# A change to a kernel

A Trainium2 kernel in raw Bass. Each change is traced through the code before it is run; then its result is given, and at the end why.

## The inputs

From the reference program:

~~~python
kernel_name = 'mk_seq_preln_d1_jaxref_r4_6215c9'
~~~

The reference program's inputs, by name, type and shape:

~~~text
L0_attn_x: float32 [8, 1024, 256]
L0_attn_in_proj_w: float32 [1024, 256]
L0_attn_conv_w: float32 [512, 512, 4]
L0_attn_conv_b: float32 [512]
L0_attn_dt_w: float32 [512, 512]
L0_attn_dt_b: float32 [512]
L0_attn_A_log: float32 [512, 16]
L0_attn_D: float32 [512]
L0_attn_B_w: float32 [16, 512]
L0_attn_C_w: float32 [16, 512]
L0_attn_out_w: float32 [256, 512]
L0_ffn_gate_w: float32 [8, 256]
L0_ffn_w_gate: float32 [8, 256, 352]
L0_ffn_w_up: float32 [8, 256, 352]
L0_ffn_w_down: float32 [8, 352, 256]
L0_ffn_sw_gate: float32 [256, 352]
L0_ffn_sw_up: float32 [256, 352]
L0_ffn_sw_down: float32 [352, 256]
L0_ffn_shared_gate_w: float32 [1, 256]
~~~

## The kernel

This version passes the check below. Parts that the changes do not touch are left out, as marked.

~~~python
from contextlib import ExitStack
import concourse.bass as bass
from concourse import mybir
F32 = mybir.dt.float32
F32R = mybir.dt.float32r
I32 = mybir.dt.int32
U32 = mybir.dt.uint32
ALU = mybir.AluOpType
ACT = mybir.ActivationFunctionType
AX = mybir.AxisListType
BATCH, SEQ, DM = 8, 1024, 256
DI, NS, TAPS = 512, 16, 4
EXPERTS, HID = 8, 352
TOK = BATCH * SEQ
P = 128
TC = 256
CHUNKS = TOK // TC
PER_SEQ = SEQ // TC
NT = TC // P
KM = DM // P
# ... lines 21 to 25 left out
PICKS = 2
TILE = TC
CAP = TOK + TILE
TILES = TOK * PICKS // TILE + EXPERTS
XG_ROWS = EXPERTS * CAP + TILE
OUT_ROWS = TOK + TILE
HALO = TAPS - 1
NEAR = 4
PIECES = NS // NEAR
THRING = 2 * HB
VRING = 8
# ... lines 37 to 41 left out
ROW = DM + 4
ID_COL, W_COL = DM, DM + 1
LN_EPS, STATE_EPS, DT_MIN, DT_MAX, CLIP = 1e-5, 1e-6, 1e-4, 1.0, 5.0
CLIP_EXP = 0.006737946999085467
EVACS, PROJ_USES, POST_USES = 8, 10, 6
HEAD = 1
class Chunk:
    def __init__(self, pair, par):
        self.pair, self.par = pair, par
        self.index = pair * 2 + par
    def plus(self, n):
        k = self.par + n
        return Chunk(self.pair + k // 2, k % 2)
    def fixed(self):
        return isinstance(self.index, int)
def wait(eng, sem, value):
    if not isinstance(value, int) or value > 0:
        eng.wait_ge(sem, value)
# ... lines 60 to 63 left out
def build(nc, x, wx, wconv, wz, wdt, wbc, wout, conv_b, dt_b, d_skip, a_log, wgate, wgu, wd, out):
# ... lines 65 to 67 left out
    b_scratch = nc.dram_tensor("b_scratch", [2, NS, TC], F32, kind="Internal").ap()
    ctx = ExitStack()
    with ctx:
        def sb(name, shape, dt=F32):
            return ctx.enter_context(nc.sbuf_tensor(name, shape, dt))
        def sem(name):
            return ctx.enter_context(nc.semaphore(name))
        w_gu = sb("w_gu", [P, KM, 2 * HID])
        w_dn = sb("w_dn", [P, HB, DM])
        w_conv = [sb(f"w_conv{i}", [P, TAPS, KM, DI], F32R) for i in range(2)]
# ... lines 78 to 80 left out
        w_out = sb("w_out", [P, KD, DM])
# ... lines 82 to 95 left out
        eps_col = sb("eps_col", [P, 1])
        neg_half = sb("neg_half", [P, NT])
        iota_i = sb("iota_i", [P, EXPERTS], I32)
        iota_f = sb("iota_f", [P, EXPERTS])
        halo_zero = sb("halo_zero", [P, KM, HALO])
        mask = sb("mask", [P, 1])
        x_in = [sb(f"x_in{i}", [P, NT, DM]) for i in range(2)]
        p_st = sb("p_st", [P, NT, 6])
# ... lines 104 to 109 stand in the diff
        dtu = [sb(f"dtu{i}", [P, KD, TC]) for i in range(2)]
        zs = [sb(f"zs{i}", [P, NT, DI]) for i in range(2)]
        c_tok = [sb(f"c_tok{i}", [P, NT, NS]) for i in range(2)]
        acc = [sb(f"acc{i}", [P, NT, DI]) for i in range(2)]
        b_all = [sb(f"b_all{i}", [P, NEAR, TC]) for i in range(2)]
        room = sb("room", [P, VRING + RING + 2, KD, TC])
        v = [room[:, i, :, :] for i in range(VRING)]
        da = [room[:, VRING + i, :, :] for i in range(RING)]
        dt = [room[:, VRING + RING + i, :, :] for i in range(2)]
        aid = [sb(f"aid{i}", [P, DI]) for i in range(2)]
        carry = sb("carry", [P, NS, KD])
        yT = sb("yT", [P, KD, TC])
        x_res = sb("x_res", [P, NT, DM])
        x1 = [sb(f"x1_{i}", [P, NT, DM]) for i in range(2)]
        o_st = sb("o_st", [P, NT, 6])
# ... lines 125 to 130 stand in the diff
        top = sb("top", [P, NT, 8])
        top_i = sb("top_i", [P, NT, 8], U32)
        top_f = sb("top_f", [P, NT, 2])
        r_in = sb("r_in", [P, 2, NT])
        r_exp = sb("r_exp", [P, 2, NT])
        r_den = sb("r_den", [P, 2, NT])
        r_w = sb("r_w", [P, 2, NT])
        w_sh = [sb(f"w_sh{i}", [P, NT]) for i in range(2)]
        w_second = [sb(f"w_second{i}", [P, NT]) for i in range(2)]
        hot = sb("hot", [P, PICKS, NT, EXPERTS])
        sel = sb("sel", [P, NT, EXPERTS])
        row_of = sb("row_of", [P, NT, EXPERTS])
        picked = sb("picked", [P, PICKS, NT, EXPERTS])
        dest_f = sb("dest_f", [P, PICKS * NT])
        dest = [sb(f"dest{i}", [P, PICKS * NT], U32) for i in range(2)]
# ... lines 146 to 160 left out
        parts = [("t_gu", KM, 2 * HID), ("t_dn", HB, DM), ("xt", NT, ROW), ("xtT", KM, TILE), ("yt", NT, DM)]
        assert max(2 * sum(k * n for _, k, n in parts), KD * (TAPS * DI + DM) + KM * DI) <= (VRING + RING + 2) * KD * TC
# ... lines 163 to 170 left out
        raw_z = late[:, KD * (TAPS * DI + DM):KD * (TAPS * DI + DM) + KM * DI].rearrange("p (k i) -> p k i", k=KM)
        raw_conv = late[:, 0:KD * TAPS * DI].rearrange("p (m t j) -> p m t j", m=KD, t=TAPS)
        raw_x = late[:, KD * TAPS * DI:KD * (TAPS * DI + DM)].rearrange("p (m i) -> p m i", m=KD)
        ids = [sb(f"ids{i}", [P, NT], U32) for i in range(2)]
        wts = [sb(f"wts{i}", [P, NT]) for i in range(2)]
        hid = sb("hid", [P, THRING, TC])
        up = sb("up", [P, 2, TC])
# ... lines 178 to 192 left out
        x_loaded = [sem(f"x_loaded{i}") for i in range(2)]
        res_loaded = sem("res_loaded")
        b_written = sem("b_written")
        b_loaded = [sem(f"b_loaded{i}") for i in range(2)]
        mask_done = sem("mask_done")
        norm_step = sem("norm_step")
        p_var_ready = sem("p_var_ready")
        p_rstd_ready = sem("p_rstd_ready")
# ... lines 201 to 207 stand in the diff
        zt_ready = sem("zt_ready")
        zs_done = sem("zs_done")
        dt_ready = sem("dt_ready")
        dtu_ready = sem("dtu_ready")
        da_ready = sem("da_ready")
        v_mul = sem("v_mul")
        v_ready = sem("v_ready")
# ... lines 215 to 226 left out
        o_var_ready = sem("o_var_ready")
        o_rstd_ready = sem("o_rstd_ready")
        xn2_ready = sem("xn2_ready")
# ... lines 230 to 233 left out
        scat_done = [sem(f"scat_done{i}") for i in range(2)]
# ... lines 235 to 255 left out
        NORM_STEPS = 2 * NT
        POST_STEPS = 1 + 2 * NT + (2 * NT + 1 + PICKS * NT) + 5 + (NT + 2) + 1
# ... lines 258 to 267 left out
        def run(body):
            body.start()
            c0 = Chunk(0, 0)
            body(c0, None, c0.plus(1), c0.plus(2))
            with body.eng.Fori(0, (CHUNKS - 4) // 2) as i:
                for c in (Chunk(i, 1), Chunk(i, 1).plus(1)):
                    body(c, c.plus(-1), c.plus(1), c.plus(2))
            for n in range(CHUNKS - 3, CHUNKS + 1):
                c = Chunk(n // 2, n % 2)
# ... lines 277 to 279 left out
            for par in range(2):
                body.tile(Chunk(0, par), False)
            with body.eng.Fori(1, TILES // 2 - 1) as i:
                for par in range(2):
                    body.tile(Chunk(i, par), False)
            for par in range(2):
                body.tile(Chunk(TILES // 2 - 1, par), par == 1)
        def counted(t):
            return Chunk(t.pair + CHUNKS // 2, t.par)
# ... lines 289 to 293 left out
        def _(sp):
            def sp_wait(sem_, value):
                wait(sp, sem_, value)
                sp.sem_inc(sp_settled, 1)
            def load_x(c):
                sp_wait(pr_ready, c.plus(-2).index * PROJ_USES + 1)
                sp.dma_start(x_in[c.par][:, :, :], x_v[c.index, :, :, :]).then_inc(x_loaded[c.par], 16)
# ... lines 301 to 308 left out
            def load_b(c, p):
                sp_wait(b_written, c.index * 16 + 16)
                sp_wait(v_mul, c.index * NS + NEAR * (p - 1))
                src = b_scratch[c.par, NEAR * p:NEAR * (p + 1), :].rearrange("n t -> (n t)") \
                    .partition_broadcast(P)
                sp.dma_start(b_all[p % 2][:, :, :].rearrange("p n t -> p (n t)"), src) \
                  .then_inc(b_loaded[p % 2], 16)
            def store(c):
                sp_wait(mix_done, c.index + 1 + HEAD)
                sp.dma_start(out_v[c.index, :, :, :], x1[c.par][:, :, :]).then_inc(x1_stored[c.par], 16)
            class Body(Phases):
                eng = sp
                def start(self):
                    for i in range(2):
                        sp.sem_inc(x1_stored[i], 16)
                    load_x(Chunk(0, 0))
                    load_x(Chunk(0, 1))
# ... lines 326 to 338 left out
                    write_b(Chunk(0, 0))
                    load_b(Chunk(0, 0), 0)
                    load_b(Chunk(0, 0), 1)
                def __call__(self, scan, post, proj, norm):
                    if norm:
                        load_x(norm)
# ... lines 345 to 354 left out
                def before_tiles(self):
# ... lines 356 to 360 left out
                    for i in range(2):
                        sp.wait_ge(scat_done[i], CHUNKS // 2 * PICKS * NT * 16 + 16)
                    self.load_tokens(Chunk(0, 0))
# ... lines 364 to 384 left out
        def _(pe):
# ... lines 386 to 390 left out
            def proj_norm(c):
                pe.wait_ge(xn_ready, c.index * NT + NT)
                wait(pe, evac, c.index * EVACS - 1)
                transposes(pr_bank[0], [x_in[c.par][:, k, b * P:(b + 1) * P] for b in range(KM) for k in range(NT)]) \
                    .then_inc(pr_ready, 1)
            def proj_conv(c, half, j):
                pe.wait_ge(evac, c.index * EVACS + 1)
                col = (2 * half + j) * P
                for x_part, w_part in PASSES:
                    if x_part:
                        pe.wait_ge(xn_low, c.index + 1)
                    for n, (t, b) in enumerate((t, b) for t in range(TAPS) for b in range(KM)):
                        last = mm(pr_bank[1 - half][:, j * TC:(j + 1) * TC], w_conv[w_part][:, t, b, col:col + P],
                                  xnT[x_part][:, b, t:t + TC], start=(n == 0 and (x_part, w_part) == PASSES[0]),
                                  stop=(n == TAPS * KM - 1 and (x_part, w_part) == PASSES[-1]))
                if j == 1:
                    last.then_inc(pr_ready, 1)
            def proj_dt(c, half):
                pe.wait_ge(evac, c.index * EVACS + 3)
                for j in range(2):
                    col = (2 * half + j) * P
                    for b in range(KD):
                        last = mm(pr_bank[1 - half][:, j * TC:(j + 1) * TC], w_dt[:, b, col:col + P],
                                  uT[:, b, :], start=(b == 0), stop=(b == KD - 1))
                last.then_inc(pr_ready, 1)
            def proj_bc(c):
                pe.wait_ge(evac, c.index * EVACS + 4)
                for b in range(KD):
                    mm(pr_bank[1][0:NS, 0:TC], w_bc[:, b, 0:NS], uT[:, b, :], start=(b == 0), stop=(b == KD - 1))
                for k in range(NT):
                    for b in range(KD):
                        last = mm(pr_bank[1][:, TC + k * NS:TC + (k + 1) * NS], uT[:, b, k * P:(k + 1) * P],
                                  w_bc[:, b, NS:2 * NS], start=(b == 0), stop=(b == KD - 1))
                last.then_inc(pr_ready, 1)
            def proj_z(c, k):
                pe.wait_ge(evac, c.index * EVACS + 5 + k)
                for n, (b, (x_part, w_part)) in enumerate((b, q) for b in range(KM) for q in PASSES):
                    last = mm(pr_bank[k][:, :], xnT[x_part][:, b, HALO + k * P:HALO + (k + 1) * P],
# ... lines 429 to 436 left out
            def state_transpose(c, n):
                pe.wait_ge(half_ready, halves(c, n + 1))
                for k in range(NT):
                    wait(pe, taken[k], c.index * NS + n)
                    transposes(tr_bank[k], [v[n % VRING][:, b, k * P:(k + 1) * P] for b in range(KD)]) \
                        .then_inc(tr_ready, 1)
            def post_y(c, h):
                pe.wait_ge(y_ready, c.index + 1)
                wait(pe, o_free, c.index * POST_USES + h + HEAD)
# ... lines 446 to 449 left out
            def post_out(c):
                pe.wait_ge(o_free, c.index * POST_USES + 2 + HEAD)
                for k in range(NT):
                    for b in range(KD):
                        last = mm(o_bank[:, k * DM:(k + 1) * DM], yT[:, b, k * P:(k + 1) * P], w_out[:, b, :],
                                  start=(b == 0), stop=(b == KD - 1))
                last.then_inc(o_ready, 1)
            def post_norm(c):
                pe.wait_ge(xn2_ready, c.index * NT + NT)
                pe.wait_ge(o_free, c.index * POST_USES + 3 + HEAD)
                transposes(o_bank, [xn2[c.par][:, k, b * P:(b + 1) * P] for b in range(KM) for k in range(NT)]) \
# ... lines 461 to 475 left out
            def gate_up(c, u, w, xT, tiled):
# ... lines 477 to 483 left out
                for g in range(2):
                    col = g * HID + u * P
                    for b in range(KM):
                        last = mm(bank[0:rows, g * TC:(g + 1) * TC], w[:, b, col:col + rows], xT[:, b, :],
                                  start=(b == 0), stop=(b == KM - 1))
                last.then_inc(gu_ready, 1)
            def down(c, w, tiled):
                pe.wait_ge(h_ready, c.index * UNITS + HB + 1 + HEAD)
                pe.wait_ge(mix_done, c.index + HEAD)
                for k in range(NT):
                    for m in range(HB):
                        rows = HROWS[m]
                        last = mm(dn_bank(tiled)[:, k * DM:(k + 1) * DM],
# ... lines 497 to 499 left out
            def tile_transpose(t):
                pe.wait_ge(xt_loaded[t.par], t.pair * 16 + 16)
# ... lines 502 to 515 left out
            class Body(Phases):
                eng = pe
                def start(self):
                    pe.sem_inc(dn_ready, 1 + HEAD)
                    pe.wait_ge(w_raw, 16 * RAW_LOADS)
                    for t in range(TAPS):
# ... lines 522 to 526 left out
                    pe.wait_ge(comp_done, TAPS * KM + 1)
                    pe.wait_ge(low_done, TAPS * KM + 1)
# ... lines 529 to 531 left out
                    proj_norm(Chunk(0, 0))
                    for slot in range(NS):
                        project(Chunk(0, 0), slot)
                    proj_norm(Chunk(0, 1))
                def __call__(self, scan, post, proj, norm):
                    for slot in range(NS):
# ... lines 538 to 553 left out
                        if norm and slot == NS - 1:
                            proj_norm(norm)
# ... lines 556 to 560 left out
                def before_tiles(self):
                    tile_transpose(Chunk(0, 0))
                def tile(self, t, last):
                    c = counted(t)
                    pe.wait_ge(o_free, CHUNKS * POST_USES + t.index + 1 + HEAD)
                    pe.wait_ge(gu_loaded[t.par], t.pair * 16 + 16)
# ... lines 567 to 570 left out
                    if not (t.fixed() and t.index == 0):
# ... lines 572 to 575 left out
                def tile_down(self, t):
                    pe.wait_ge(dn_loaded[t.par], t.pair * 16 + 16)
# ... lines 578 to 580 left out
        def _(act):
            af = nc.scalar.activation
            def decays(c, n):
                if n == 0:
                    act.wait_ge(dt_ready, c.index + 1)
                wait(act, half_ready, halves(c, n - RING + 1))
                for b in range(KD):
                    last = af(da[n % RING][:, b, :], dt[c.par][:, b, :], ACT.Exp, scale=neg_a[:, b, n:n + 1])
                last.then_inc(da_ready, 1)
            def add_eps(c, n, h):
                act.wait_ge(v_mul, c.index * NS + n + 1)
                wait(act, half_ready, bank_free(c, n, h))
                af(v_slot(n, h)[:, :], v[n % VRING][:, 2 * h:2 * h + 2, :].rearrange("p b t -> p (b t)"), ACT.Identity,
                   bias=eps_col[:, 0:1]).then_inc(v_ready, 1)
            def keep_last(c, n):
                act.wait_ge(half_ready, halves(c, n + 1))
                src = v[n % VRING][:, :, TC - 1]
                if c.par:
                    if n == 0:
                        act.wait_ge(mask_done, c.pair + 1)
                    af(carry[:, n, :], src, ACT.Copy, scale=mask[:, 0:1]).then_inc(carry_done, 1)
                else:
                    af(carry[:, n, :], src, ACT.Copy).then_inc(carry_done, 1)
            def aid_product(c, n):
                i = n - AIDED[0]
                act.wait_ge(tr_ready, c.index * NS * NT + NT * n + NT)
                wait(act, aid_added, c.index * len(AIDED) + i - 1)
                af(aid[i % 2][:, :], tr_bank[1][:, :], ACT.Copy, scale=c_tok[c.par][:, 1, n:n + 1]) \
# ... lines 609 to 626 stand in the diff
                done = c.index * PROJ_USES
                if slot in (2, 4):
                    h = slot // 2 - 1
                    act.wait_ge(pr_ready, done + 2 + h)
                    for j in range(2):
                        b = 2 * h + j
                        last = af(uT[:, b, :], pr_bank[1 - h][:, j * TC:(j + 1) * TC], ACT.Identity,
                                  bias=vec[:, 0, b:b + 1])
                    last.then_inc(evac, 1)
                if slot == 7:
                    for h in range(2):
                        act.wait_ge(pr_ready, done + 4 + h)
                        for j in range(2):
                            b = 2 * h + j
                            last = af(dt[c.par][:, b, :], pr_bank[1 - h][:, j * TC:(j + 1) * TC], ACT.Sigmoid,
                                      bias=vec[:, 1, b:b + 1])
                        last.then_inc(evac, 1)
                if slot == 8:
                    act.wait_ge(pr_ready, done + 6)
                    wait(act, b_written, c.index * 16)
                    af(b_row[:, :], pr_bank[1][0:NS, 0:TC], ACT.Copy).then_inc(b_ready, 1)
                    af(c_tok[c.par][:, :, :], pr_bank[1][:, TC:TC + NT * NS].rearrange("p (k n) -> p k n", k=NT),
                       ACT.Copy).then_inc(evac, 1)
                if slot in (9, 10):
                    k = slot - 9
                    act.wait_ge(pr_ready, done + 7 + k)
                    wait(act, y_ready, c.index - 1)
                    af(zs[c.par][:, k, :], pr_bank[k][:, :], ACT.Tanh, scale=0.5).then_inc(zt_ready, 1)
                if slot in (14, 15):
                    k = slot - 14
                    act.wait_ge(pr_ready, done + 9 + k)
                    af(acc[c.par][:, k, :], pr_bank[k][:, :], ACT.Copy).then_inc(evac, 1)
            def finish(c, slot):
                if slot in (1, 2):
                    h = slot - 1
# ... lines 662 to 667 stand in the diff
                if slot == 9:
                    act.wait_ge(r_in_ready, c.index * 2 + 2)
                    af(r_exp[:, :, :], r_in[:, :, :], ACT.Exp).then_inc(r_exp_ready, 1)
            def gate(c, u, tiled):
                rows = HROWS[u]
                bank = gu_bank(c, u, tiled)
                act.wait_ge(gu_ready, c.index * UNITS + u + 1)
                act.wait_ge(dn_ready, c.index + HEAD)
                af(hid[0:rows, hid_slot(c, u), :], bank[0:rows, 0:TC], ACT.Tanh, scale=0.5).then_inc(th_ready, 1)
                act.wait_ge(h_ready, c.index * UNITS + u + HEAD)
                af(up[0:rows, (c.par + u) % 2, :], bank[0:rows, TC:2 * TC], ACT.Copy).then_inc(up_ready, 1)
            class Body(Phases):
                eng = act
                def start(self):
                    act.sem_inc(up_ready, 1 + HEAD)
# ... lines 683 to 694 stand in the diff
                    for n in range(DECAY_LEAD):
                        decays(Chunk(0, 0), n)
                    for n, h in ((0, 0), (0, 1), (1, 0)):
                        add_eps(Chunk(0, 0), n, h)
                def __call__(self, scan, post, proj, norm):
                    def ahead(n):
                        return (None, 0) if not scan else (scan, n) if n < NS else (proj, n - NS)
                    for slot in range(NS):
                        c, n = ahead(slot + 1)
                        if c:
                            add_eps(c, n, 1)
                        if scan and slot - 1 in AIDED:
                            aid_product(scan, slot - 1)
                        if post:
# ... lines 709 to 714 stand in the diff
                        c, n = ahead(slot + 2)
                        if c:
                            add_eps(c, n, 0)
                        if scan:
                            keep_last(scan, slot)
                        c, n = ahead(slot + DECAY_LEAD)
                        if c:
                            decays(c, n)
                        if norm and slot == NS - 1:
                            take_normed(norm)
                def before_tiles(self):
                    self.turned(Chunk(0, 0))
                def turned(self, t):
                    act.wait_ge(o_ready, CHUNKS * POST_USES + t.index + 1)
                    af(xtT[t.par], o_bank[:, :].rearrange("p (b t) -> p b t", b=KM), ACT.Copy).then_inc(o_free, 1)
                def tile(self, t, last):
# ... lines 731 to 735 left out
                    if not (t.fixed() and t.index == 0):
# ... lines 737 to 740 left out
                def tile_out(self, t):
                    act.wait_ge(dn_ready, counted(t).index + 2 + HEAD)
                    if not (t.fixed() and t.pair == 0):
                        act.wait_ge(sent[t.par], t.pair * NT * 16)
                    act.wait_ge(ids_ready, t.index + 1)
                    for k in range(NT):
                        last = af(yt[t.par][:, k, :], dn_bank(True)[:, k * DM:(k + 1) * DM], ACT.Copy,
                                  scale=wts[t.par][:, k:k + 1])
# ... lines 749 to 753 left out
        def _(pool):
            def b_times_dtu(c, n):
# ... lines 756 to 760 left out
                wait(pool, tr_ready, c.index * NS * NT + NT * (n - VRING + 1))
                wait(pool, carry_done, c.index * NS + n - VRING + 1)
                row = b_all[piece % 2][:, n % NEAR:n % NEAR + 1, :].to_broadcast([P, KD, TC])
                nc.gpsimd.tensor_tensor(out=v[n % VRING][:, :, :], in0=dtu[c.par][:, :, :], in1=row, op=ALU.mult) \
                    .then_inc(v_mul, 1)
            def aid_sum(c, n):
                i = n - AIDED[0]
                pool.wait_ge(aid_ready, c.index * len(AIDED) + i + 1)
                pool.wait_ge(taken[1], c.index * NS + n)
# ... lines 770 to 778 stand in the diff
                pool.sem_inc(pool_settled, 1)
                for k in range(NT):
                    m = n * NT + k
                    nc.gpsimd.indirect_dma_start(
                        out=xg[:, :], out_offset=bass.IndirectOffsetOnAxis(ap=dest[c.par][:, m:m + 1], axis=0),
                        in_=xn2[c.par][:, k, :], in_offset=None).then_inc(scat_done[c.par], 16)
            def hidden(c, u):
# ... lines 786 to 789 left out
                nc.gpsimd.tensor_tensor(out=block_, in0=block_, in1=up[0:rows, (c.par + u) % 2, :], op=ALU.mult) \
                    .then_inc(h_ready, 1)
            class Body(Phases):
                eng = pool
                def start(self):
# ... lines 795 to 800 left out
                    nc.gpsimd.memset(halo_zero[:, :, :], 0.0).then_inc(pool_const, 1)
                    nc.gpsimd.memset(mask[:, :], 0.0).then_inc(pool_const, 1)
                    nc.gpsimd.memset(zeros[:, :, :], 0.0).then_inc(pool_const, 1)
                    nc.gpsimd.memset(xn2[0][:, :, DM:ROW], 0.0)
                    nc.gpsimd.memset(xn2[1][:, :, DM:ROW], 0.0)
# ... lines 806 to 814 left out
                    nc.gpsimd.iota(iota_i[:, :], pattern=[[1, EXPERTS]], base=0, channel_multiplier=0) \
                        .then_inc(pool_const, 1)
                    nc.gpsimd.memset(neg_half[:, :], -0.5).then_inc(pool_const, 1)
                    pool.wait_ge(pool_const, 11)
                    for i in range(2):
                        pool.dma_start(xg[EXPERTS * CAP + i * P:EXPERTS * CAP + (i + 1) * P, :], zeros[:, i, :]) \
                            .then_inc(scat_done[i], 16)
# ... lines 822 to 828 stand in the diff
                    for n in range(MUL_LEAD):
                        b_times_dtu(Chunk(0, 0), n)
                def __call__(self, scan, post, proj, norm):
                    for slot in range(NS):
                        n = slot + MUL_LEAD
                        if scan and n < NS:
                            b_times_dtu(scan, n)
                        if scan and proj and n >= NS:
                            b_times_dtu(proj, n - NS)
# ... lines 838 to 846 stand in the diff
                        if post and slot == 11:
                            scatter(post, 0)
                        if post and slot == 15:
                            scatter(post, 1)
                def before_tiles(self):
                    for i in range(2):
                        pool.wait_ge(x1_stored[i], 16 * (CHUNKS // 2) + 16)
                    pool.wait_ge(dump_zero, 16 * NT)
                def tile(self, t, last):
                    hidden(counted(t), 0)
                    hidden(counted(t), 1)
                    if not (t.fixed() and t.index == 0):
# ... lines 859 to 862 left out
                def send(self, t):
                    pool.wait_ge(yt_ready, t.index + 1)
                    pool.wait_ge(ids_ready, t.index + 1)
                    if not (t.fixed() and t.index == 0):
                        last = t.plus(-1)
                        pool.wait_ge(sent[last.par], (last.pair + 1) * NT * 16)
# ... lines 869 to 876 left out
        def _(dve):
            vec_e = nc.vector
            def settle():
                dve.sem_inc(settled, 1)
            class Steps:
                def __init__(self, sem_, per, c):
                    self.sem, self.per, self.c, self.k = sem_, per, c, 0
                def did(self, ins):
                    self.k += 1
# ... lines 886 to 892 stand in the diff
                settle()
# ... lines 894 to 922 stand in the diff
                                    in1=xnT[0][:, :, HALO:HALO + TC], op=ALU.subtract).then_inc(xn_low, 1)
            def proj_dt(c):
                dve.wait_ge(evac, c.index * EVACS + 5)
                d = dt[c.par][:, :, :]
                vec_e.tensor_scalar(out=d, in0=d, scalar1=DT_MIN, scalar2=DT_MAX, op0=ALU.max, op1=ALU.min) \
                    .then_inc(dt_ready, 1)
                dve.wait_ge(dt_ready, c.index + 1)
                vec_e.tensor_tensor(out=dtu[c.par][:, :, :], in0=d, in1=uT[:, :, :], op=ALU.mult) \
                    .then_inc(dtu_ready, 1)
            def proj_gate(c, k):
                dve.wait_ge(zt_ready, c.index * NT + k + 1)
                g = zs[c.par][:, k, :]
                vec_e.scalar_tensor_tensor(out=g, in0=g, scalar=1.0, in1=pr_bank[k][:, :], op0=ALU.add,
                                           op1=ALU.mult).then_inc(zs_done, 1)
            def scans(c, n, flag):
# ... lines 938 to 943 left out
                wait(dve, carry_done, c.plus(-1).index * NS + n + 1)
                for h in range(2):
                    dve.wait_ge(v_ready, halves(c, n) + h + 1)
                    for j in range(2):
                        b = 2 * h + j
                        init = 0.0 if c.fixed() and c.index == 0 else carry[:, n, b:b + 1]
                        s = v[n % VRING][:, b, :]
                        last = vec_e.tensor_tensor_scan(s, da[n % RING][:, b, :], v_slot(n, h)[:, j * TC:(j + 1) * TC],
                                                        init, ALU.mult, ALU.add)
                    last.then_inc(half_ready, 1)
            def c_times_state(c, n):
                for k in range(NT):
# ... lines 956 to 965 left out
                    vec_e.scalar_tensor_tensor(out=a, in0=tr_bank[k][:, :], scalar=c_tok[c.par][:, k, n:n + 1],
                                               in1=a, op0=ALU.mult, op1=ALU.add).then_inc(taken[k], 1)
            def post_gate(c):
# ... lines 969 to 972 left out
                vec_e.scalar_tensor_tensor(out=a, in0=a, scalar=0.5, in1=zs[c.par][:, :, :], op0=ALU.mult,
                                           op1=ALU.mult).then_inc(y_ready, 1)
            def finish(c, slot, step):
                if slot == 0:
                    post_gate(c)
                if slot == 4:
                    dve.wait_ge(o_ready, c.index * POST_USES + 3)
                    dve.wait_ge(res_loaded, c.index * 16 + 16)
                    dve.wait_ge(x1_stored[c.par], c.pair * 16 + 16)
                    r = x1[c.par][:, :, :].rearrange("p k d -> p (k d)")
                    step.did(vec_e.tensor_tensor(out=r, in0=o_bank[:, :], in1=x_res[:, :, :]
                                                 .rearrange("p k d -> p (k d)"), op=ALU.add))
# ... lines 985 to 995 stand in the diff
                        .then_inc(o_free, 1)
                    dve.wait_ge(o_free, c.index * POST_USES + 5 + HEAD)
                    settle()
                    for k in range(NT):
                        step.did(vec_e.max(top[:, k, :], lg[:, k, 0:EXPERTS]))
                    step.sync()
                    vec_e.tensor_tensor(out=r_in[:, 0, :], in0=top[:, :, 1], in1=top[:, :, 0], op=ALU.subtract) \
                        .then_inc(r_in_ready, 1)
                    vec_e.tensor_scalar_mul(r_in[:, 1, :], lg[:, :, EXPERTS], -1.0).then_inc(r_in_ready, 1)
                    for k in range(NT):
                        step.did(vec_e.max_index(top_i[:, k, :], top[:, k, :], lg[:, k, 0:EXPERTS]))
                    step.sync()
                    step.did(vec_e.tensor_copy(top_f[:, :, :], top_i[:, :, 0:2]))
                    step.sync()
                    for k in range(NT):
                        for n in range(PICKS):
                            step.did(vec_e.tensor_scalar(out=hot[:, n, k, :], in0=iota_f[:, :],
                                                         scalar1=top_f[:, k, n:n + 1], scalar2=None,
                                                         op0=ALU.is_equal))
                    step.sync()
                    vec_e.tensor_tensor(out=sel[:, :, :], in0=hot[:, 0, :, :], in1=hot[:, 1, :, :], op=ALU.add) \
                        .then_inc(sel_ready, 1)
                if slot == 10:
                    dve.wait_ge(r_exp_ready, c.index + 1)
                    step.did(vec_e.tensor_scalar_add(r_den[:, :, :], r_exp[:, :, :], 1.0))
                    step.sync()
                    step.did(vec_e.reciprocal(r_w[:, :, :], r_den[:, :, :]))
                    step.sync()
                    step.did(vec_e.tensor_scalar_mul(r_w[:, :, :], r_w[:, :, :], 0.5))
                    step.sync()
                    step.did(vec_e.tensor_copy(w_sh[c.par][:, :], r_w[:, 1, :]))
                    vec_e.tensor_copy(xn2[c.par][:, :, W_COL], r_w[:, 0, :])
                    step.did(vec_e.tensor_tensor(out=w_second[c.par][:, :], in0=r_exp[:, 0, :],
                                                 in1=r_w[:, 0, :], op=ALU.mult))
                if slot == 10:
                    dve.wait_ge(o_ready, c.index * POST_USES + 6)
                    for k in range(NT):
                        last = vec_e.tensor_tensor(out=row_of[:, k, :], in0=o_bank[:, k * EXPERTS:(k + 1) * EXPERTS],
                                                   in1=base[:, :], op=ALU.add)
                        step.did(last)
                    step.sync()
                    vec_e.tensor_tensor(out=base[:, :], in0=o_bank[:, NT * EXPERTS:(NT + 1) * EXPERTS],
                                        in1=base[:, :], op=ALU.add).then_inc(o_free, 1)
                    for n in range(PICKS):
                        last = vec_e.tensor_tensor(out=picked[:, n, :, :], in0=hot[:, n, :, :], in1=row_of[:, :, :],
                                                   op=ALU.mult)
                    step.did(last)
                    step.sync()
                    step.did(vec_e.tensor_reduce(dest_f[:, :], picked[:, :, :, :]
                                                 .rearrange("p n k e -> p (n k) e"), AX.X, ALU.add))
                    step.sync()
                    vec_e.tensor_copy(xn2[c.par][:, :, ID_COL].bitcast(U32), token_f[:, :])
                    vec_e.tensor_copy(dest[c.par][:, :], dest_f[:, :]).then_inc(dest_ready, 1)
                if slot == 15:
                    dve.wait_ge(scat_done[c.par], c.pair * PICKS * NT * 16 + 16 + NT * 16)
                    vec_e.tensor_copy(xn2[c.par][:, :, W_COL], w_second[c.par][:, :]).then_inc(dest_ready, 1)
                    step.did(vec_e.tensor_scalar_add(token_f[:, :], token_f[:, :], float(TC)))
                    assert step.k == POST_STEPS, step.k
            def gated(c, u, tiled):
# ... lines 1055 to 1058 left out
                vec_e.scalar_tensor_tensor(out=h, in0=h, scalar=1.0, in1=gu_bank(c, u, tiled)[0:rows, 0:TC],
                                           op0=ALU.add, op1=ALU.mult).then_inc(hg_ready, 1)
            def mix(c):
                dve.wait_ge(dn_ready, c.index + 2 + HEAD)
                for k in range(NT):
                    r = x1[c.par][:, k, :]
                    last = vec_e.scalar_tensor_tensor(out=r, in0=dn_bank(False)[:, k * DM:(k + 1) * DM],
                                                      scalar=w_sh[c.par][:, k:k + 1], in1=r, op0=ALU.mult,
                                                      op1=ALU.add)
                last.then_inc(mix_done, 1)
            def tile_table():
                done = [0]
                def did(ins):
                    done[0] += 1
                    ins.then_inc(table_step, 1)
                    dve.wait_ge(table_step, done[0])
                full = [P, TILES, EXPERTS]
                did(vec_e.tensor_copy(tab_zero[:, :], base[:, :]))
                did(vec_e.tensor_tensor(out=n_tok[:, :], in0=base[:, :], in1=first_row[:, :], op=ALU.subtract))
# ... lines 1078 to 1082 left out
                did(vec_e.tensor_tensor_scan(n_incl[:, :], ones[:, 0:EXPERTS], n_tiles[:, :], 0.0, ALU.mult, ALU.add))
# ... lines 1084 to 1086 left out
                did(vec_e.tensor_tensor(out=past_t[:, :, :], in0=past[:, :, :],
                                        in1=n_tiles[:, :].unsqueeze(1).to_broadcast(full), op=ALU.mult))
                did(vec_e.tensor_reduce(t_used[:, :], past_t[:, :, :], AX.X, ALU.add))
                did(vec_e.tensor_tensor(out=t_row[:, :], in0=step_f[:, :], in1=t_used[:, :], op=ALU.subtract))
# ... lines 1091 to 1096 left out
            class Body(Phases):
                eng = dve
                def start(self):
# ... lines 1100 to 1104 left out
                    for b in range(KD):
                        last = vec_e.tensor_scalar(out=diag_d[:, b, :], in0=ident[:, :], scalar1=vec[:, 2, b:b + 1],
                                                   scalar2=None, op0=ALU.mult)
                    last.then_inc(dve_const, 1)
                    vec_e.tensor_copy(step_f[:, :], step_i[:, :])
                    vec_e.tensor_copy(token_f[:, :], token_i[:, :])
                    vec_e.tensor_copy(iota_f[:, :], iota_i[:, :]).then_inc(dve_const, 1)
                    dve.wait_ge(dve_const, 2)
                    vec_e.tensor_scalar_mul(first_row[:, :], iota_f[:, :], float(CAP))
                    vec_e.tensor_scalar_mul(base[:, :], iota_f[:, :], float(CAP))
                    dve.wait_ge(a_exp_done, 1)
# ... lines 1116 to 1124 stand in the diff
                                            in1=w_conv[0][:, n // KM, n % KM, :], op=ALU.subtract) \
                            .then_inc(low_done, 1)
# ... lines 1127 to 1132 stand in the diff
                                        op0=ALU.is_gt).then_inc(dve_const, 1)
                    dve.wait_ge(dve_const, 5)
                    self.flag = dve.value_load(a_flag[0:1, 0:1], min_val=0, max_val=1)
                    proj_dt(Chunk(0, 0))
                    proj_gate(Chunk(0, 0), 0)
                    proj_gate(Chunk(0, 0), 1)
                def __call__(self, scan, post, proj, norm):
                    step = Steps(post_step, POST_STEPS, post) if post else None
                    for slot in range(NS):
                        if slot == 2 and scan and not scan.par:
                            wait(dve, carry_done, scan.index * NS)
                            vec_e.tensor_scalar(out=mask[:, :], in0=mask[:, :], scalar1=-1.0, scalar2=1.0,
                                                op0=ALU.mult, op1=ALU.add).then_inc(mask_done, 1)
# ... lines 1146 to 1150 left out
                            c_times_state(post, NS - 1)
                        if slot > 0 and scan:
                            c_times_state(scan, slot - 1)
                        if post:
                            finish(post, slot, step)
                        if proj and slot == 8:
                            proj_dt(proj)
                        if proj and slot in (12, 13):
# ... lines 1159 to 1166 stand in the diff
                            if slot == MIX_SLOT:
                                mix(post)
                def before_tiles(self):
                    tile_table()
                def tile(self, t, last):
                    dve.wait_ge(xt_loaded[t.par], t.pair * 16 + 16)
                    if not (t.fixed() and t.pair == 0):
                        dve.wait_ge(sent[t.par], t.pair * NT * 16)
# ... lines 1175 to 1180 left out
def kernel(**inputs):
# ... lines 1182 to 1195 left out
    dn = np.concatenate([dn, np.zeros((FFNS, HB * P - HID, DM), dn.dtype)], axis=1)
    arrays = {
        "x": cont(g["L0_attn_x"].reshape(TOK, DM)),
        "wx": rows(in_w[0:DI]),
        "wconv": cont(g["L0_attn_conv_w"].transpose(1, 2, 0).reshape(KD, P, TAPS, DI).transpose(1, 0, 2, 3)),
# ... lines 1201 to 1210 left out
        "wd": cont(dn.reshape(FFNS, HB, P, DM).transpose(0, 2, 1, 3)),
# ... lines 1212 to 1215 left out
    out = nc.dram_tensor("out_0", (OUT_ROWS, DM), F32, kind="ExternalOutput").ap()
    build(nc, *args, out)
    r = run_bass_kernel_spmd(nc, [{f"in_{k}": a for k, a in arrays.items()}], core_ids=[0])
    return r.results[0]["out_0"][:TOK].reshape(BATCH, SEQ, DM)
~~~

## The check

Each version is built for the chip and then run in the instruction-level simulator with its race detector on. The run must end, and the outputs must be finite and agree with the reference within bounds. A version can fail by a data race, a semaphore race, a deadlock, NaN or inf, wrong values, a read of memory that it has not written, or a refusal by the build. The simulator fills memory that was never written with NaN and refuses most reads of bytes that still belong to an earlier tile.

## Change 1, to the kernel above

~~~diff
--- before.py
+++ after.py
@@ -104,6 +104,8 @@
         p_mv = sb("p_mv", [P, NT, 2])
         p_var = sb("p_var", [P, NT])
         p_rstd = sb("p_rstd", [P, NT])
+        p_neg = sb("p_neg", [P, NT])
+        p_shift = sb("p_shift", [P, NT])
         xnT = [sb(f"xnT{i}", [P, KM, HALO + TC], F32R) for i in range(2)]
         uT = sb("uT", [P, KD, TC])
         b_row = sb("b_row", [NS, TC])
@@ -125,6 +127,8 @@
         o_mv = sb("o_mv", [P, NT, 2])
         o_var = sb("o_var", [P, NT])
         o_rstd = sb("o_rstd", [P, NT])
+        o_neg = sb("o_neg", [P, NT])
+        o_shift = sb("o_shift", [P, NT])
         xn2 = [sb(f"xn2_{i}", [P, NT, ROW]) for i in range(2)]
         xn2T = sb("xn2T", [P, KM, TC])
         lg = sb("lg", [P, NT, FFNS])
@@ -201,7 +205,6 @@
         xn_ready = sem("xn_ready")
         pr_ready = sem("pr_ready")
         halo_done = sem("halo_done")
-        halo_low = sem("halo_low")
         xn_low = sem("xn_low")
         evac = sem("evac")
         b_ready = sem("b_ready")
@@ -609,18 +612,29 @@
                     .then_inc(taken[1], 1)
                 act.wait_ge(taken[1], c.index * NS + n + 1)
                 act.sem_inc(aid_ready, 1)
+            def normed(dst, src, scale, shift, ready):
+                for k in range(NT):
+                    af(dst[:, k, 0:DM], src[:, k, :], ACT.Identity, scale=scale[:, k:k + 1],
+                       bias=shift[:, k:k + 1]).then_inc(ready, 1)
+            def norm_apply(c):
+                act.wait_ge(p_rstd_ready, c.index * 2 + 2)
+                normed(x_in[c.par], x_in[c.par], p_rstd, p_shift, xn_ready)
             def take_normed(c):
                 act.wait_ge(pr_ready, c.index * PROJ_USES + 1)
                 if c.fixed() and c.index == 0:
-                    af(xnT[0][:, :, 0:HALO], halo_zero[:, :, :], ACT.Copy)
+                    for part in xnT:
+                        af(part[:, :, 0:HALO], halo_zero[:, :, :], ACT.Copy)
                 else:
-                    tail = xnT[0][:, :, TC:TC + HALO]
+                    act.wait_ge(xn_low, c.index)
                     if c.par == 0:
                         act.wait_ge(mask_done, c.pair)
-                        af(xnT[0][:, :, 0:HALO], tail, ACT.Copy, scale=mask[:, 0:1]).then_inc(halo_done, 1)
-                    else:
-                        af(xnT[0][:, :, 0:HALO], tail, ACT.Copy).then_inc(halo_done, 1)
-                    act.wait_ge(halo_done, c.index)
+                    for part in xnT:
+                        tail = part[:, :, TC:TC + HALO]
+                        if c.par == 0:
+                            af(part[:, :, 0:HALO], tail, ACT.Copy, scale=mask[:, 0:1]).then_inc(halo_done, 1)
+                        else:
+                            af(part[:, :, 0:HALO], tail, ACT.Copy).then_inc(halo_done, 1)
+                    act.wait_ge(halo_done, c.index * 2)
                 af(xnT[0][:, :, HALO:HALO + TC], pr_bank[0][:, :].rearrange("p (b t) -> p b t", b=KM), ACT.Copy) \
                     .then_inc(evac, 1)
             def project(c, slot):
@@ -662,6 +676,10 @@
                     act.wait_ge(o_ready, c.index * POST_USES + h + 1)
                     af(yT[:, 2 * h:2 * h + 2, :], o_bank[:, :].rearrange("p (b t) -> p b t", b=2), ACT.Copy) \
                         .then_inc(o_free, 1)
+                if slot == 5:
+                    act.wait_ge(o_rstd_ready, c.index * 2 + 2)
+                    act.wait_ge(scat_done[c.par], c.pair * PICKS * NT * 16 + 16)
+                    normed(xn2[c.par], x1[c.par], o_rstd, o_shift, xn2_ready)
                 if slot == 6:
                     act.wait_ge(o_ready, c.index * POST_USES + 4)
                     af(xn2T[:, :, :], o_bank[:, :].rearrange("p (b t) -> p b t", b=KM), ACT.Copy).then_inc(o_free, 1)
@@ -683,12 +701,15 @@
                     act.wait_ge(w_early, 16 * EARLY_LOADS)
                     af(a_exp[:, :, :], a_raw[:, :, :], ACT.Exp).then_inc(a_exp_done, 1)
                     for n in range(TAPS * KM):
+                        if n == TAPS:
+                            norm_apply(Chunk(0, 0))
                         act.wait_ge(comp_mm, n + 1)
                         af(w_conv[0][:, n // KM, n % KM, :], banks[n][:, :], ACT.Copy).then_inc(comp_done, 1)
                     af(w_z[0][:, :, :], raw_z, ACT.Copy).then_inc(comp_done, 1)
                     act.wait_ge(pool_const, 11)
                     act.wait_ge(dve_const, 3)
                     take_normed(Chunk(0, 0))
+                    norm_apply(Chunk(0, 1))
                     for slot in range(NS):
                         project(Chunk(0, 0), slot)
                     take_normed(Chunk(0, 1))
@@ -709,6 +730,8 @@
                             finish(post, slot)
                         if proj:
                             project(proj, slot)
+                        if norm and slot == 4:
+                            norm_apply(norm)
                         if post:
                             for u in units_of(slot):
                                 gate(post, u, False)
@@ -770,9 +793,12 @@
                 wait(pool, aid_added, c.index * len(AIDED) + i)
                 a = acc[c.par][:, 1, :]
                 nc.gpsimd.tensor_tensor(out=a, in0=a, in1=aid[i % 2][:, :], op=ALU.add).then_inc(aid_added, 1)
-            def rstd(out, var, ready, done, c):
+            def rstd(out, var, neg, shift, ready, done, c):
                 pool.wait_ge(ready, c.index + 1)
                 nc.gpsimd.tensor_tensor(out=out[:, :], in0=var[:, :], in1=neg_half[:, :], op=ALU.pow) \
+                    .then_inc(done, 1)
+                pool.wait_ge(done, c.index * 2 + 1)
+                nc.gpsimd.tensor_tensor(out=shift[:, :], in0=neg[:, :], in1=out[:, :], op=ALU.mult) \
                     .then_inc(done, 1)
             def scatter(c, n):
                 pool.wait_ge(dest_ready, c.index * 2 + n + 1)
@@ -822,7 +848,7 @@
                         pool.dma_start(out[TOK + i * P:TOK + (i + 1) * P, :], zeros[:, 0, 0:DM]) \
                             .then_inc(dump_zero, 16)
                     for n in range(2):
-                        rstd(p_rstd, p_var, p_var_ready, p_rstd_ready, Chunk(0, n))
+                        rstd(p_rstd, p_var, p_neg, p_shift, p_var_ready, p_rstd_ready, Chunk(0, n))
                     pool.wait_ge(dve_const, 4)
                     nc.gpsimd.partition_all_reduce(a_max[:, 1:2], a_max[:, 0:1], P, bass.bass_isa.ReduceOp.max) \
                         .then_inc(a_max_done, 1)
@@ -838,9 +864,9 @@
                         if scan and slot - 1 in AIDED:
                             aid_sum(scan, slot - 1)
                         if post and slot == 4:
-                            rstd(o_rstd, o_var, o_var_ready, o_rstd_ready, post)
+                            rstd(o_rstd, o_var, o_neg, o_shift, o_var_ready, o_rstd_ready, post)
                         if norm and slot == 2:
-                            rstd(p_rstd, p_var, p_var_ready, p_rstd_ready, norm)
+                            rstd(p_rstd, p_var, p_neg, p_shift, p_var_ready, p_rstd_ready, norm)
                         if post:
                             for u in units_of(slot):
                                 hidden(post, u)
@@ -886,7 +912,8 @@
                     ins.then_inc(self.sem, 1)
                 def sync(self):
                     dve.wait_ge(self.sem, self.c.index * self.per + self.k)
-            def stats(c, src, st, mv, var, step, ready):
+            def stats(c, src, st, mv, var, neg, step, ready, done):
+                wait(dve, done, c.index * 2)
                 for k in range(NT):
                     step.did(vec_e.bn_stats(st[:, k, :], src[:, k, :]))
                 step.sync()
@@ -894,29 +921,13 @@
                 for k in range(NT):
                     step.did(vec_e.bn_aggr(mv[:, k, :], st[:, k, :]))
                 step.sync()
+                vec_e.tensor_scalar_mul(neg[:, :], mv[:, :, 0], -1.0)
                 vec_e.tensor_scalar_add(var[:, :], mv[:, :, 1], LN_EPS).then_inc(ready, 1)
-            def normed(dst, src, mv, rstd, ready):
-                for k in range(NT):
-                    vec_e.tensor_scalar(out=dst[:, k, 0:DM], in0=src[:, k, :], scalar1=mv[:, k, 0:1],
-                                        scalar2=rstd[:, k:k + 1], op0=ALU.subtract, op1=ALU.mult).then_inc(ready, 1)
             def norm_stats(c):
                 dve.wait_ge(x_loaded[c.par], c.pair * 16 + 16)
-                stats(c, x_in[c.par], p_st, p_mv, p_var, Steps(norm_step, NORM_STEPS, c), p_var_ready)
-            def norm_apply(c):
-                dve.wait_ge(p_rstd_ready, c.index + 1)
-                normed(x_in[c.par], x_in[c.par], p_mv, p_rstd, xn_ready)
+                wait(dve, xn_ready, c.index * NT)
+                stats(c, x_in[c.par], p_st, p_mv, p_var, p_neg, Steps(norm_step, NORM_STEPS, c), p_var_ready, p_rstd_ready)
             def low_normed(c):
-                if c.fixed() and c.index == 0:
-                    vec_e.tensor_copy(xnT[1][:, :, 0:HALO], halo_zero[:, :, :])
-                else:
-                    tail = xnT[1][:, :, TC:TC + HALO]
-                    if c.par == 0:
-                        dve.wait_ge(mask_done, c.pair)
-                        vec_e.tensor_scalar(out=xnT[1][:, :, 0:HALO], in0=tail, scalar1=mask[:, 0:1], scalar2=None,
-                                            op0=ALU.mult).then_inc(halo_low, 1)
-                    else:
-                        vec_e.tensor_copy(xnT[1][:, :, 0:HALO], tail).then_inc(halo_low, 1)
-                    dve.wait_ge(halo_low, c.index)
                 dve.wait_ge(evac, c.index * EVACS + 1)
                 vec_e.tensor_tensor(out=xnT[1][:, :, HALO:HALO + TC],
                                     in0=pr_bank[0][:, :].rearrange("p (b t) -> p b t", b=KM),
@@ -985,11 +996,7 @@
                     step.sync()
                     dve.sem_inc(x1_ready, 1)
                     dve.sem_inc(o_free, 1)
-                    stats(c, x1[c.par], o_st, o_mv, o_var, step, o_var_ready)
-                if slot == 5:
-                    dve.wait_ge(o_rstd_ready, c.index + 1)
-                    dve.wait_ge(scat_done[c.par], c.pair * PICKS * NT * 16 + 16)
-                    normed(xn2[c.par], x1[c.par], o_mv, o_rstd, xn2_ready)
+                    stats(c, x1[c.par], o_st, o_mv, o_var, o_neg, step, o_var_ready, o_rstd_ready)
                 if slot == 8:
                     dve.wait_ge(o_ready, c.index * POST_USES + 5)
                     vec_e.tensor_copy(lg[:, :, :], o_bank[:, 0:NT * FFNS].rearrange("p (k e) -> p k e", k=NT)) \
@@ -1116,9 +1123,7 @@
                     vec_e.tensor_scalar_mul(neg_a[:, :, :], a_exp[:, :, :], -1.0).then_inc(dve_const, 1)
                     vec_e.reduce_max(a_max[:, 0:1], a_exp[:, :, :].rearrange("p b n -> p (b n)"), AX.X) \
                         .then_inc(dve_const, 1)
-                    for n in range(2):
-                        norm_stats(Chunk(0, n))
-                        norm_apply(Chunk(0, n))
+                    norm_stats(Chunk(0, 0))
                     for n in range(TAPS * KM):
                         dve.wait_ge(comp_done, n + 1)
                         vec_e.tensor_tensor(out=w_conv[1][:, n // KM, n % KM, :], in0=banks[n][:, :],
@@ -1127,6 +1132,7 @@
                     dve.wait_ge(comp_done, TAPS * KM + 1)
                     vec_e.tensor_tensor(out=w_z[1][:, :, :], in0=raw_z, in1=w_z[0][:, :, :], op=ALU.subtract) \
                         .then_inc(low_done, 1)
+                    norm_stats(Chunk(0, 1))
                     low_normed(Chunk(0, 0))
                     dve.wait_ge(a_max_done, 1)
                     vec_e.tensor_scalar(out=a_flag[:, :], in0=a_max[:, 1:2], scalar1=CLIP, scalar2=None,
@@ -1159,8 +1165,6 @@
                             proj_gate(proj, slot - 12)
                         if norm and slot == 2:
                             norm_stats(norm)
-                        if norm and slot == 3:
-                            norm_apply(norm)
                         if post:
                             for u in units_of(slot):
                                 gated(post, u, False)
~~~

### Trace

1. The diff, in order.
 - Four new [P, NT] F32 tiles: p_neg, p_shift, o_neg, o_shift. Semaphore halo_low is dropped.
 - ACT gains `normed` and `norm_apply`. `take_normed` now makes the halos of both xnT parts and waits `halo_done` at `c.index * 2`. `finish` slot 5 writes xn2. `norm_apply` appears twice in start and at slot 4.
 - Pool `rstd` gains a product `shift = neg * rstd` and counts two per chunk.
 - DVE `stats` gains neg and a `done` wait; `norm_stats` waits xn_ready. DVE loses its normed, norm_apply, xnT[1] halo and slot 5. `norm_stats(Chunk(0, 1))` moves behind the compensation loop.

2. Arithmetic and legality. Old: `(x - mean) * rstd`. New: Identity of `rstd * x + shift`, shift = -mean * rstd, equal up to fp32 rounding. ScalarE takes scale and bias as per-partition [P, 1] operands, which `scale[:, k:k + 1]` and `shift[:, k:k + 1]` are. Pool works on SBUF only. The in-place write of x_in uses one access pattern for both sides. The tiles add 4 x 8 bytes of data per partition; the SBUF total cannot be formed.

3. Are new counts consistent? `rstd` increments `done` to 2c+1, waits 2c+1, then increments to 2c+2. c=0: 1, 2; c=1: 3, 4; c=31: 63, 64. ACT waits `c.index * 2 + 2`; DVE waits `c.index * 2` before reusing var and neg, skipped at c=0. halo_done gets nothing at c=0, then two per chunk: 2 at c=1, 62 at c=31, as waited. The calls of `stats` and `rstd` match the new parameter lists. The step counts do not move, since neither neg nor the removed normed used `step.did`.

4. Is neg ready when Pool reads it? `tensor_scalar_mul(neg...)` has no increment, but the next DVE instruction writes var and increments `ready`; the Trainium skill's PSUM page gives the VectorE queue as strict FIFO. Both read mv after `step.sync()`. Within Pool, the product reads out behind a wait on the pow's own increment, which the GPSIMD page demands only across cores anyway.

5. Can Pool overwrite p_rstd or p_shift while ACT still reads chunk c-1? DVE `wait(dve, xn_ready, c.index * NT)` precedes the p_var_ready increment for c, and Pool waits on that. At c=1 the value is 2, reached only after both ACT instructions of chunk 0. Ordered.

6. The same question for o_rstd and o_shift, where stats has no xn2_ready wait. DVE slot 4 waits `o_ready >= c * 6 + 3`. PE reaches post_out(c) after post_norm(c-1), which waited `xn2_ready >= (c-1) * NT + NT`. So ACT's reads of chunk c-1 precede DVE's stats, then o_var_ready, then Pool's write. A chain through PE closes it.

7. x_in: DMA to DVE by x_loaded, DVE to Pool by p_var_ready, Pool to ACT by p_rstd_ready, ACT to PE by xn_ready. bn_stats ends before p_var_ready, so ACT's overwrite is behind it. The reload waits `pr_ready` of the chunk two back, after its transposes.

8. Halo of xnT[1], now ACT's. Written tail: DVE's low_normed(c-1), covered by `act.wait_ge(xn_low, c.index)`. Readers of the old halo: PE conv and z of c-1, ahead of proj_norm(c) whose pr_ready ACT has waited on. Could DVE overwrite the tail before ACT reads it? low_normed(c) waits `evac >= c * 8 + 1`, whose increment follows `act.wait_ge(halo_done, c.index * 2)`. PE reads xnT[1] only after xn_low c+1, so it sees the new halo. For chunk 0 both zero copies precede the evac instruction in ACT order, and pool_const 11 covers halo_zero.

9. The mask. For c=2, ACT waits mask_done 1, the toggle at scan 0 slot 2. The next toggle waits `carry_done >= 32`, and ACT issues those keep_last instructions after take_normed(2). Both scaled copies read the right mask.

10. Removed DVE waits. scat_done at slot 5 also protected DVE's writes to xn2 ID_COL and W_COL and to dest[c.par] from scatter c-2. Is that lost? ACT now waits scat_done at slot 5, and DVE slot 10 begins with `dve.wait_ge(r_exp_ready, c.index + 1)`, incremented by ACT at slot 9. All those DVE writes follow. It also covers the Pool memset of columns DM to ROW at the first chunk. ACT writes columns 0:DM, disjoint. Earlier PE reads of xn2[c.par] ended before ACT's slot 6 wait of chunk c-2.

11. x1 is read by ACT at slot 5. The next DVE write is mix, behind dn_ready; PE's gate_up needs xn2T, which ACT copies at slot 6 after slot 5. Ordered.

12. Start-up deadlock? ACT does comps 0 to 3, then norm_apply(0) needs p_rstd_ready 2. DVE runs norm_stats(0) before its comp loop, needing only x_loaded and a_exp_done, ACT's first instruction. Pool answers, then blocks in rstd for chunk 1. ACT finishes comps and w_z (comp_done 9); DVE reaches low_done 9, then norm_stats(1) with xn_ready already 2. PE passes both its waits, transposes chunk 0, and pr_ready is 1; take_normed(0) gives evac 1. Pool gives p_rstd_ready 4, ACT runs norm_apply(1), and DVE goes on to low_normed(0). a_max_done follows on Pool. PE's proj_norm(1) needs xn_ready 4 and evac 7, both supplied; take_normed(1) needs xn_low 1, supplied by low_normed(0). No cycle.

13. Steady-state deadlock? ACT slot 4 needs Pool's slot 2 rstd, which needs DVE's slot 2 stats. The scans there use v_ready that ACT issued at slot 1 or before. ACT slot 5 needs Pool slot 4 and DVE slot 4; post_out's o_free comes from ACT slots 1 and 2. Where a slot has one, Pool's aid_sum needs the aid_product of the same step, issued at the same ACT slot. PE's post_norm needs ACT slot 5, and ACT asks for its result only at slot 6. MUL_LEAD and PE's slot placement are in left-out lines; the printed chains show no backward edge. With scan or norm absent at the end, the new calls are guarded by `if norm` and `if post`.

14. Is the xn_low wait in take_normed at slot 15 a new risk? ACT first waits pr_ready of proj_norm(c), and PE's conv passes of c-1 already waited xn_low c. So it adds no dependence.

15. Weighing: no fault was found. The riskiest new access is the xn2 normalization on ACT with DVE's column and dest writes after it; `dve.wait_ge(r_exp_ready, c.index + 1)` closes it, and for the halo the evac order closes it. The forecast is a pass, with residual risk in left-out slot placement and in rounding near routing ties.

Verdict before the run: it passes the check (chance of passing: 87 in 100).

### Result

The version passed the check. It also gave the right result on a Trainium2 chip.

## Why change 1 passed

A near version failed with a data race:

~~~text
RaceCondition: Single-core race (core 0)
READ(p_shift) without proper synchronization with prior op WRITE(p_shift) which is Pool instruction #28, but this READ is only synchronized with Pool instructions through #26.
Prior Instruction I-6152 :  PL TensorTensor wait:S[p_rstd_ready]>=3 out=[dt.float32@p_shift_set:[[2, 128], [1, 2]]] in=[dt.float32@p_neg_set:[[2, 128], [1, 2]], dt.float32@p_rstd_set:[[2, 128], [1, 2]]] op=AluOpType.mult  update:S[p_rstd_ready]++1
[cut]
~~~

From that version to this one:

~~~diff
--- before.py
+++ after.py
@@ -702,4 +702,6 @@
                     af(a_exp[:, :, :], a_raw[:, :, :], ACT.Exp).then_inc(a_exp_done, 1)
                     for n in range(TAPS * KM):
+                        if n == TAPS:
+                            norm_apply(Chunk(0, 0))
                         act.wait_ge(comp_mm, n + 1)
                         af(w_conv[0][:, n // KM, n % KM, :], banks[n][:, :], ACT.Copy).then_inc(comp_done, 1)
@@ -707,7 +709,6 @@
                     act.wait_ge(pool_const, 11)
                     act.wait_ge(dve_const, 3)
-                    for n in range(2):
-                        norm_apply(Chunk(0, n))
                     take_normed(Chunk(0, 0))
+                    norm_apply(Chunk(0, 1))
                     for slot in range(NS):
                         project(Chunk(0, 0), slot)
@@ -925,4 +926,5 @@
             def norm_stats(c):
                 dve.wait_ge(x_loaded[c.par], c.pair * 16 + 16)
+                wait(dve, xn_ready, c.index * NT)
                 stats(c, x_in[c.par], p_st, p_mv, p_var, p_neg, Steps(norm_step, NORM_STEPS, c), p_var_ready, p_rstd_ready)
             def low_normed(c):
@@ -1122,6 +1124,5 @@
                     vec_e.reduce_max(a_max[:, 0:1], a_exp[:, :, :].rearrange("p b n -> p (b n)"), AX.X) \
                         .then_inc(dve_const, 1)
-                    for n in range(2):
-                        norm_stats(Chunk(0, n))
+                    norm_stats(Chunk(0, 0))
                     for n in range(TAPS * KM):
                         dve.wait_ge(comp_done, n + 1)
@@ -1132,4 +1133,5 @@
                     vec_e.tensor_tensor(out=w_z[1][:, :, :], in0=raw_z, in1=w_z[0][:, :, :], op=ALU.subtract) \
                         .then_inc(low_done, 1)
+                    norm_stats(Chunk(0, 1))
                     low_normed(Chunk(0, 0))
                     dve.wait_ge(a_max_done, 1)
~~~

The easiest place to break was the single `p_shift` (with `p_rstd`), written by Pool for every chunk and read by ACT in `norm_apply`. The old consumer was DVE itself, which applied each chunk before the next stats; moving the apply to ACT removed that order.

One line that restores it is `wait(dve, xn_ready, c.index * NT)` in `norm_stats`. For chunk 1 it asks for 2, which both ACT instructions of chunk 0 must supply. Only then does DVE raise `p_var_ready`, and Pool's `rstd` waits on that before rewriting the tiles.

The near version lacked this wait and ran both `norm_stats` back to back, so Pool could begin chunk 1 while ACT had passed only `p_rstd_ready` 2. Its message fits: the write, I-6152, waits `S[p_rstd_ready]>=3`, chunk 1's product. The READ, synchronized only through Pool #26, is likely chunk 0's `norm_apply`, although the message does not name the reader.

The relocated calls let ACT apply chunk 0 midway through the compositions and DVE take chunk 1's stats after them. An order behind the last reader before an overwrite is required by the code's single buffer and by the message. The version passed the simulator, and separately gave the right result on a chip.

The trace in hindsight. The forecast was right. Step 5 covers it: `wait(dve, xn_ready, c.index * NT)`, 2 at chunk 1. Step 15 ranked xn2 as riskiest; the near failure was on `p_shift`.

False details:
- Step 9, "ACT issues those keep_last instructions after take_normed(2)": of the 32 increments, chunk 0's 16 come before it; chunk 1's 16 come after, which still orders the mask.
- Step 12, "needing only x_loaded and a_exp_done": DVE also waits `dve_const` 2 there, and lines before it are left out.
- Step 8, "Readers of the old halo: PE conv and z of c-1": `proj_z` reads columns from `HALO + k * P` on, so only the conv reads the halo columns; the order argued there still holds.

Step 13 rested on left-out lines: AIDED and MUL_LEAD are not printed, nor PE's slot placement, which step 6's PE order also used. The result settles the deadlock and routing-tie doubts for this check.

To carry over. When the read of a single-buffered per-chunk value moves from the engine that starts the next chunk to another engine, check that the next chunk's producer chain waits for that reader's completion, including in the start-up code.
